# A change to a kernel

A Trainium2 kernel in Tile for eight cores. Each change is traced through the code before it is run; then its result is given, and at the end why.

## The inputs

From the reference program:

~~~python
kernel_name = 'mk_flamingo_gated_d2_seqx_r4_e2530a'
~~~

The reference program's inputs, by name, type and shape, before any split over the cores:

~~~text
x: bfloat16 [8, 112, 256]
ctx_1024: bfloat16 [8, 375, 256]
g_xattn: bfloat16 [2]
g_ffn: bfloat16 [2]
L0_xattn_Wq: bfloat16 [256, 256]
L0_xattn_Wkv: bfloat16 [256, 512]
L0_xattn_Wp: bfloat16 [256, 256]
L0_xattn_bp: bfloat16 [256]
L0_xattn_ln_g: bfloat16 [16]
L0_xattn_ln_b: bfloat16 [16]
L0_ffn_weight: bfloat16 [256, 256]
L0_ffn_aux_weight1: bfloat16 [256, 256]
L0_ffn_aux_weight2: bfloat16 [256, 256]
L0_ffn_bias: bfloat16 [256]
L1_xattn_Wq1: bfloat16 [256, 512]
L1_xattn_Wk1: bfloat16 [256, 512]
L1_xattn_Wv1: bfloat16 [256, 512]
L1_xattn_Wk2: bfloat16 [256, 512]
L1_xattn_Wv2: bfloat16 [256, 512]
L1_xattn_Wo: bfloat16 [512, 256]
L1_xattn_bo: bfloat16 [256]
L1_ffn_gate_w: bfloat16 [8, 256]
L1_ffn_gate_up_proj: bfloat16 [8, 2048, 256]
L1_ffn_down_proj: bfloat16 [8, 256, 1024]
~~~

## The kernel

This version passes the check below. Parts that the changes do not touch are left out, as marked.

~~~python
import concourse.bass as bass
from concourse import mybir
BF = mybir.dt.bfloat16
F16 = mybir.dt.float16
F32 = mybir.dt.float32
A = mybir.ActivationFunctionType
OP = mybir.AluOpType
X = mybir.AxisListType.X
GROUP = [list(range(8))]
EPS = 1e-5
ALL = ("core_a", "core_b", "hbm")
T, C = 112, 375
PARTS = ((0, 160), (160, 96))
CAP = 384
def input_shard_spec():
    return {
        "x": (ALL, None, None),
        "ctx_1024": (ALL, None, None),
        "L1_ffn_gate_up_proj": (ALL, None, None),
        "L1_ffn_down_proj": (ALL, None, None),
    }
def kernel(tc, ins, outs):
    nc = tc.nc
    out = outs[0]
    with (
        tc.sbuf_pool(name="w", bufs=1) as wp,
        tc.sbuf_pool(name="sb", bufs=1) as sp,
        tc.sbuf_pool(name="rot", bufs=3) as rp,
        tc.psum_pool(name="ps", bufs=1) as pp,
    ):
        n_ps = [0]
        def psum(tag, shape, dt=F32):
            n_ps[0] += 1
            return pp.tile(shape, dt, tag=tag, name=f"{tag}{n_ps[0]}", bufs={"s": 2, "st": 3}.get(tag, 1))
        def sb(name, shape, dt=BF):
            return sp.tile(shape, dt, name=name, tag=name)
        def load(t, src):
            nc.sync.dma_start(out=t, in_=src)
        def rows(key):
            return ins[key].rearrange("(k p) n -> p k n", p=128)
        def wload(key, n):
            t = wp.tile([128, ins[key].shape[0] // 128, n], BF, name=key + "_t", tag=key)
            load(t[:], rows(key))
            return t
        def row(ap):
            return ap.rearrange("(o n) -> o n", o=1)
        ctx_t = sb("ctx_t", [125, 3, 256])
        load(ctx_t[:], ins["ctx_1024"][0].rearrange("(c p) f -> p c f", p=125))
        wk0 = wp.tile([128, 2, 256], BF, name="wk0", tag="wk0")
# ... lines 50 to 59 left out
        wv0 = wp.tile([128, 2, 256], BF, name="wv0", tag="wv0")
# ... lines 61 to 63 left out
        load(gates[:, 2:4], row(ins["g_ffn"]))
        bias = sb("bias", [1, 3, 256])
        load(bias[:, 0, :], row(ins["L0_xattn_bp"]))
        load(bias[:, 1, :], row(ins["L1_xattn_bo"]))
        load(bias[:, 2, :], row(ins["L0_ffn_bias"]))
        wpj = wload("L0_xattn_Wp", 256)
        wk2 = wload("L1_xattn_Wk2", 512)
# ... lines 71 to 74 left out
        gun = wp.tile([128, 16, 256], BF, name="gun", tag="gun")
# ... lines 76 to 81 left out
        dnn = wp.tile([128, 2, 1024], BF, name="dnn", tag="dnn")
# ... lines 83 to 87 left out
        )
        order.__enter__()
        pool_order = tc.manual_schedule(engines={mybir.EngineType.Pool})
        pool_order.__enter__()
        ident = sb("ident", [128, 128])
        nc.gpsimd.memset(ident[:], 0.0)
        nc.gpsimd.affine_select(
            out=ident[:], in_=ident[:], compare_op=OP.not_equal, fill=1.0, base=0,
            pattern=[[-1, 128]], channel_multiplier=1,
        )
        nc.scalar.preload_act_table_set("natural_log_exp_and_others")
        identh = sb("identh", [128, 128], F16)
        epsc = sb("epsc", [128, 1], F32)
        nc.vector.memset(epsc[:], EPS)
        mhalf = sb("mhalf", [128, 1], F32)
        nc.vector.memset(mhalf[:], -0.5)
        ones = sb("ones", [128, 128])
        nc.vector.memset(ones[:], 1.0)
        p_dve = nc.vector.partition_id()
        own = bass.ds(p_dve + 256, 1)
        q_nat = sb("q_nat", [T, 16, 32], F16)
        nc.vector.memset(q_nat[:], 0.0)
        k_nat = sb("k_nat", [125, 3, 16, 32], F16)
        nc.vector.memset(k_nat[:], 0.0)
        nc.vector.memset(k_nat[:, :, :, 16:17], 0.25)
        nc.gpsimd.tensor_copy(identh[:], ident[:])
        gro = sb("gro", [1, 2, 4, 32])
        nc.gpsimd.memset(gro[:], 0.0)
        nc.gpsimd.memset(gro[:, 0, :, 16:17], 1.0)
        cen = sb("cen", [128, 2, 256])
        nc.gpsimd.memset(cen[:], -1.0 / 256)
        for k in range(2):
            nc.gpsimd.affine_select(
                out=cen[:, k, :], in_=cen[:, k, :], compare_op=OP.not_equal, fill=1.0 - 1.0 / 256, base=128 * k,
                pattern=[[-1, 256]], channel_multiplier=1,
            )
        def warm_pe(n, tag="o"):
            p = psum(tag, [128, 4, 128])
            for _ in range(n):
                nc.tensor.matmul(p[:], ident[:], ident[:].unsqueeze(1).broadcast_to([128, 4, 128]), start=True, stop=True)
        def ln_stats(src, name, on_act=False):
            st = rp.tile([T, 6], F32, tag="ln_st", name=name + "_st")
            nc.vector.bn_stats(st[:], src)
            mv = rp.tile([T, 2], F32, tag="ln_mv", name=name + "_mv")
            nc.vector.bn_aggr(mv[:], st[:])
            rs = rp.tile([T, 1], F32, tag="ln_rs", name=name + "_rs")
            ve = rp.tile([T, 1], F32, tag="ln_ve", name=name + "_ve")
            if on_act:
                nc.scalar.activation(ve[:], mv[:, 1:2], A.Ln, bias=epsc[0:T, :])
                nc.scalar.activation(rs[:], ve[:], A.Exp, scale=-0.5)
            else:
                nc.vector.tensor_scalar_add(ve[:], mv[:, 1:2], EPS)
                nc.gpsimd.tensor_tensor(rs[:], ve[:], mhalf[0:T, :], op=OP.pow)
            return mv, rs
        def transpose2(dst, src, dt, idt, tag="st"):
            p = psum(tag, [128, 2, T], dt)
            for k in range(2):
                nc.tensor.transpose(p[:, k, :], src[:, k * 128 : (k + 1) * 128], idt[0:T, 0:T])
            nc.vector.tensor_copy(dst, p[:])
        def centre(key, src, mu, eng0, eng1):
            mb = sb("mb" + key, [128, 2, 16], F16)
            eng0.tensor_scalar(mb[:], mu[:], 1.0 / 16, None, op0=OP.mult)
            wc = sb("wc" + key, [128, 2, 16, 16], F16)
            for k, eng in enumerate((eng0, eng1)):
                eng.tensor_tensor(
                    wc[:, k], src[:, k, :].rearrange("p (h d) -> p h d", d=16),
                    mb[:, k, :].unsqueeze(2).broadcast_to([128, 16, 16]), op=OP.subtract,
                )
            return wc
        def sumsq(src_ps, np_, nch, name):
            sq = sb(name + "_sq", [np_, nch, 256], F32)
            nc.scalar.activation(sq[:], src_ps, A.Square)
            ss = sb(name + "_ss", [np_, nch * 16], F32)
            nc.vector.reduce_sum(ss[:], sq[:].rearrange("p c (h d) -> p (c h) d", d=16), axis=X)
            return ss
        def rstd(ss, np_, nch, name):
            ve = sb(name + "_ve", [np_, nch * 16], F32)
            nc.scalar.activation(ve[:], ss[:], A.Ln, bias=epsc[0:np_, :], scale=1.0 / 16)
            rs = sb(name + "_rs", [np_, nch * 16], F32)
            nc.scalar.activation(rs[:], ve[:], A.Exp, scale=-0.5)
            return rs
        def head_scale(dst, src_ps, rs, np_, nch):
            for c in range(nch):
                nc.vector.tensor_tensor(
                    dst[:, c], src_ps[:, c, :].rearrange("p (h d) -> p h d", d=16),
                    rs[:, c * 16 : (c + 1) * 16].unsqueeze(2).broadcast_to([np_, 16, 16]), op=OP.mult,
                )
        wcT = sb("wcT", [128, 2, 256])
        wa1T = sb("wa1T", [128, 2, 256])
        w012 = sb("w012", [128, 2, 256])
        def fold(step, eng, tag="s"):
            lhs, rhs, dst = ((fw, cen, wcT), (fa1, wcT, wa1T), (wa1T, fa2, w012))[step]
            p = psum(tag, [128, 2, 256])
            for m in range(2):
                for k in range(2):
                    nc.tensor.matmul(
                        p[:, m, :], lhs[:, k, m * 128 : (m + 1) * 128], rhs[:, k, :], start=(k == 0), stop=(k == 1)
                    )
            eng(dst[:], p[:])
# ... lines 187 to 211 left out
        muq = sb("muq", [128, 2, 16], F32)
        nc.vector.reduce_sum(muq[:], wq[:].rearrange("p k (h d) -> p k h d", d=16), axis=X)
        xn = sb("xn", [T, 256], F16)
        nc.vector.tensor_scalar(xn[:], x_t[:], mvx[:, 0:1], rsx[:], op0=OP.subtract, op1=OP.mult)
        wqc = centre("q", wq, muq, nc.vector, nc.gpsimd)
        warm_pe(2)
        xnT = sb("xnT", [128, 2, T], F16)
        p = psum("st", [128, 2, T], F16)
        for k in range(2):
            nc.tensor.transpose(p[:, k, :], xn[:, k * 128 : (k + 1) * 128], identh[0:T, 0:T])
        ssa = sumsq(kpa[:], 125, 2, "ka")
        nc.scalar.copy(xnT[:], p[:])
        ssb = sumsq(kpb, 125, 1, "kb")
        fold(0, nc.scalar.copy, "o")
        for k in range(2):
            nc.tensor.matmul(
# ... lines 228 to 230 left out
        for z in range(2):
            nc.tensor.matmul(
                gp[:, z : z + 1], gro[:, z].rearrange("p a b -> p (a b)"), ones[0:1, 0:1], start=True, stop=True
            )
        gbk = sb("gbk", [128, 2], F32)
# ... lines 236 to 241 left out
        for c in range(3):
            for k in range(2):
                nc.tensor.matmul(
                    vpa[:, c, :] if c < 2 else vpb[:], ctxT[:, k, c * 125 : (c + 1) * 125],
                    wv0[:, k, :], start=(k == 0), stop=(k == 1),
                )
        head_scale(k_nat[:, 0:1, :, 0:16], kpa[:, 0:1, :], rsa, 125, 1)
        pf1 = []
        fold(1, lambda d, p: pf1.append((d, p)), "st")
        ssq = sumsq(qp, T, 1, "q")
        rsb = rstd(ssb, 125, 1, "kb")
        head_scale(k_nat[:, 1:2, :, 0:16], kpa[:, 1:2, :], rsa[:, 16:32], 125, 1)
        rsq = rstd(ssq, T, 1, "q")
        head_scale(k_nat[:, 2:3, :, 0:16], kpb, rsb, 125, 1)
        head_scale(q_nat[:, :, 0:16].unsqueeze(1), qp, rsq, T, 1)
        P0 = [sb(f"P0_{j}", [125, 3, 128], F16) for j in range(6)]
        P1 = [sb(f"P1_{j}", [125, 4, 128], F16) for j in range(4)]
        for t in P0 + P1:
            nc.gpsimd.memset(t[:, :, T:128], 0.0)
        identf = sb("identf", [T, T], F32)
        nc.gpsimd.tensor_copy(identf[:], ident[0:T, 0:T])
        ovf = sb("ovf", [T, 8, 256])
        nc.gpsimd.memset(ovf[:], 0.0)
        selTa = sb("selTa", [128, CAP // 128, 8, 128])
        nc.gpsimd.memset(selTa[:, :, :, T:128], 0.0)
        dgw = sb("dgw", [T, 8, 128])
        nc.gpsimd.memset(dgw[:, :, T:128], 0.0)
        slots = sb("slots", [T, 8 * T], F16)
        nc.gpsimd.iota(slots[:], [[1, 8 * T]], base=1, channel_multiplier=0, allow_small_or_imprecise_dtypes=True)
        before = sb("before", [T, T])
        rest = sb("rest", [T, T])
        for t, fill in ((before, 0.0), (rest, 1.0)):
            nc.gpsimd.memset(t[:], 1.0 - fill)
            nc.gpsimd.affine_select(
                out=t[:], in_=t[:], compare_op=OP.is_gt, fill=fill, base=0, pattern=[[1, T]], channel_multiplier=-1,
            )
        QT = sb("QT", [128, 4, T], F16)
        QM = sb("QM", [128, 4, T], F16)
        KT = sb("KT", [128, 4, C], F16)
        def affine(eng, dst, src, g):
            if eng == "v":
                nc.vector.tensor_scalar(dst, src, g[:, 0:1], g[:, 1:2], op0=OP.mult, op1=OP.add)
            else:
                nc.scalar.activation(dst, src, A.Identity, bias=g[:, 1:2], scale=g[:, 0:1])
        def k_group(i, eng):
            p = psum("st", [128, 3, 128], F16)
            for c in range(3):
                nc.tensor.transpose(
                    p[:, c, 0:125], k_nat[:, c, 4 * i : 4 * i + 4, :].rearrange("p h d -> p (h d)"), identh[0:125, 0:125]
                )
            affine(eng, KT[:, i, :].rearrange("p (c f) -> p c f", c=3), p[:, :, 0:125], gbk)
        def q_group(i):
            return q_nat[:, 4 * i : 4 * i + 4, :].rearrange("p h d -> p (h d)")
        k_group(0, "v")
        qt = psum("st", [128, 4, T], F16)
        for i in range(4):
            nc.tensor.transpose(qt[:, i, :], q_group(i), identh[0:T, 0:T])
        affine("v", QT[:], qt[:], gbq)
        k_group(1, "v")
        nc.scalar.copy(v0[:, 2, :, 0:16], vpb[:].rearrange("p (h d) -> p h d", d=16))
        nc.scalar.copy(*pf1[0])
        nc.scalar.copy(v0[:, 0:2, :, 0:16], vpa[:].rearrange("p c (h d) -> p c h d", d=16))
        o0 = psum("o", [128, 16, 17])
        def scores0(g):
            i, jj = g // 2, g % 2
            s = psum("s", [T, 2, 512])
            for j in range(2):
                r = 32 * (2 * jj + j)
                nc.tensor.matmul(
                    s[:, j, 0:C], QT[r : r + 16, i, :], KT[r : r + 16, i, :], start=True, stop=True, tile_position=(r, 0)
                )
            nc.vector.tensor_reduce(q_nat[:, 2 * g : 2 * g + 2, 16], s[:, :, 0:C], axis=X, op=OP.max, negate=True)
        def pv0(h):
            for c in range(3):
                nc.tensor.matmul(o0[:, h, :], P0[h % 6][:, c, :], v0[:, c, h, :], start=(c == 0), stop=(c == 2))
        def shifted0(h0):
            sts = [psum("st", [125, 3, T]) for _ in range(2)]
            for j in range(2):
                for c in range(3):
                    i, r = (h0 + j) // 4, 32 * ((h0 + j) % 4)
                    nc.tensor.matmul(
                        sts[j][:, c, :], KT[r : r + 17, i, c * 125 : (c + 1) * 125], QM[r : r + 17, i, :],
                        start=True, stop=True, tile_position=(r, 0),
                    )
            return sts
        def exp0(h0, sts):
            for j in range(2):
                nc.scalar.activation(P0[(h0 + j) % 6][:, :, 0:T], sts[j][:], A.Exp)
# ... lines 330 to 336 left out
        def query_group(i):
            p = psum("st", [128, T], F16)
            nc.tensor.transpose(p[:], q_group(i), identh[0:T, 0:T])
            affine("a", QM[:, i, :], p[:], gbq)
        a0 = sb("a0", [T, 256], F16)
        a0T = sb("a0T", [128, 2, T], F16)
        def heads_out(k):
            rc = sb(f"rc0_{k}", [T, 8], F32)
            nc.vector.reciprocal(rc[:], o0[0:T, 8 * k : 8 * k + 8, 16])
            ks = slice(128 * k, 128 * k + 128)
            nc.vector.tensor_tensor(
                a0[:, ks].rearrange("p (h d) -> p h d", d=16), o0[0:T, 8 * k : 8 * k + 8, 0:16],
                rc[:].unsqueeze(2).broadcast_to([T, 8, 16]), op=OP.mult,
            )
        def heads_turn(k, tag):
            p = psum(tag, [128, T], F16)
            nc.tensor.transpose(p[:], a0[:, 128 * k : 128 * k + 128], identh[0:T, 0:T])
            nc.vector.tensor_copy(a0T[:, k, :], p[:])
        query_group(0)
        for i in range(4):
            if i == 0:
                scores0(3)
            else:
                exp0(4 * i - 2, sb_prev)
            sa = shifted0(4 * i)
# ... lines 362 to 370 left out
            if i == 2:
                pj = psum("s", [T, 256])
                nc.tensor.matmul(pj[:], ones[0:1, 0:T], bias[:, 0, :], start=True, stop=False)
                fbp = psum("s", [T, 256])
                nc.tensor.matmul(fbp[:], ones[0:1, 0:T], bias[:, 2, :], start=True, stop=True)
                fbias = sb("fbias", [T, 256])
                nc.vector.tensor_copy(fbias[:], fbp[:])
# ... lines 378 to 384 left out
            if i == 2:
                heads_out(0)
        nc.tensor.matmul(pj[:], a0T[:, 0, :], wpj[:, 0, :], start=False, stop=False)
        exp0(14, sb_prev)
        nc.scalar.preload_act_table_set("exp_and_others")
        pv0(14)
        pv0(15)
        guT = wp.tile([128, 2, 2048], BF, name="guT", tag="guT")
        dnT = wp.tile([128, 8, 256], BF, name="dnT", tag="dnT")
        def gu_fill(z, q, eng, tag="s"):
            p = psum(tag, [128, 2, 2, 128], BF)
            for k in range(2):
                for i in range(2):
                    nc.tensor.transpose(p[:, k, i, :], gun[:, 8 * z + 2 * q + i, k * 128 : (k + 1) * 128], ident[:])
            c0 = z * 1024 + q * 256
            eng(guT[:, :, c0 : c0 + 256].rearrange("p k (i f) -> p k i f", i=2), p[:])
        def dn_fill(q, eng, tag="s"):
            p = psum(tag, [128, 2, 256], BF)
            for i in range(2):
                for k in range(2):
                    nc.tensor.transpose(p[:, i, k * 128 : (k + 1) * 128], dnn[:, k, (2 * q + i) * 128 : (2 * q + i + 1) * 128], ident[:])
            eng(dnT[:, 2 * q : 2 * q + 2, :], p[:])
        def k2_fill(i):
            p = psum("s", [128, C])
            for k in range(2):
                nc.tensor.matmul(p[:], wk2[:, k, i * 128 : (i + 1) * 128], ctxT[:, k, :], start=(k == 0), stop=(k == 1))
            nc.scalar.copy(KT1[:, i, 112:487], p[:])
        def v2_fill(c):
            p = psum("s", [125, 512])
            for k in range(2):
                nc.tensor.matmul(p[:], ctxT[:, k, c * 125 : (c + 1) * 125], wv2[:, k, :], start=(k == 0), stop=(k == 1))
            nc.scalar.copy(v1[:, 1 + c, :, 0:64], p[:].rearrange("p (h d) -> p h d", d=64))
        KT1 = sb("KT1", [128, 4, 487], F16)
        hpad = sb("hpad", [128, 2, 125], F16)
        nc.gpsimd.memset(hpad[:, :, 0:13], 0.0)
        PN = [sb(f"PN_{j}", [T, 2, 500], F16) for j in range(2)]
        for t in PN:
            nc.gpsimd.memset(t[:, :, 0:13], 0.0)
        v1 = sb("v1", [125, 4, 8, 65], F16)
        nc.gpsimd.memset(v1[:, :, :, 64:65], 1.0)
        gp = psum("st", [T, 4])
        nc.tensor.matmul(gp[:], ones[0:1, 0:T], gates[:], start=True, stop=True)
        tg = sb("tg", [T, 4], F32)
        nc.scalar.activation(tg[:], gp[:], A.Tanh)
        k2_fill(0)
        heads_out(1)
        heads_turn(1, "st")
        nc.tensor.matmul(pj[:], a0T[:, 1, :], wpj[:, 1, :], start=False, stop=True)
        x1b = sb("x1b", [T, 256])
        nc.vector.scalar_tensor_tensor(x1b[:], pj[:], tg[:, 0:1], x_t[:], op0=OP.mult, op1=OP.add)
        _, rs1 = ln_stats(x1b[:], "ln1")
        x1 = sb("x1", [T, 256], F32)
        nc.vector.scalar_tensor_tensor(x1[:], pj[:], tg[:, 0:1], x_t[:], op0=OP.mult, op1=OP.add)
        k2_fill(1)
        x1T = sb("x1T", [128, 2, T])
        p = psum("st", [128, 2, T], BF)
        for k in range(2):
            nc.tensor.transpose(p[:, k, :], x1b[:, k * 128 : (k + 1) * 128], ident[0:T, 0:T])
        nc.scalar.copy(x1T[:], p[:])
        pf = psum("st", [T, 256])
        for k in range(2):
            nc.tensor.matmul(pf[:], x1T[:, k, :], w012[:, k, :], start=(k == 0), stop=(k == 1))
        k2_fill(2)
        gsum = sb("gsum", [8, 1], F32)
        nc.vector.reduce_sum(gsum[:], gw[:], axis=X)
        gmean = sb("gmean", [8, 1], F32)
        nc.vector.tensor_scalar_mul(gmean[:], gsum[:], 1.0 / 256)
        th = sb("th", [T, 256], F32)
        nc.vector.scalar_tensor_tensor(th[:], pf[:], rs1[:], fbias[:], op0=OP.mult, op1=OP.add)
        nc.scalar.activation(th[:], th[:], A.Tanh)
        gwc = sb("gwc", [8, 256], F32)
        nc.vector.tensor_scalar(gwc[:], gw[:], gmean[:], None, op0=OP.subtract)
        tgh = sb("tgh", [T, 1], F32)
        nc.vector.tensor_scalar_mul(tgh[:], tg[:, 3:4], 0.5)
        k2_fill(3)
        for c in range(3):
            v2_fill(c)
        x2 = sb("x2", [T, 256], F32)
        nc.vector.scalar_tensor_tensor(x2[:], th[:], tg[:, 2:3], x1[:], op0=OP.mult, op1=OP.add)
        mv2, rs2 = ln_stats(x2[:], "ln2")
        h2 = sb("h2", [T, 256], F16)
        nc.vector.tensor_scalar(h2[:], x2[:], mv2[:, 0:1], rs2[:], op0=OP.subtract, op1=OP.mult)
        transpose2(hpad[:, :, 13:125], h2[:], F16, identh)
        QT1 = sb("QT1", [128, 4, T], F16)
        for h in range(2):
            for w, scale in ((wq1, True), (wk1, False)):
                p = psum("st", [128, 2, T])
                for i in range(2):
# ... lines 473 to 477 left out
                if scale:
                    nc.scalar.mul(QT1[:, 2 * h : 2 * h + 2, :], p[:], 0.125)
                else:
                    nc.vector.tensor_copy(KT1[:, 2 * h : 2 * h + 2, 0:T], p[:])
        def own_values():
            p = psum("o", [125, 512])
            for k in range(2):
                nc.tensor.matmul(p[:], hpad[:, k, :], wv1[:, k, :], start=(k == 0), stop=(k == 1))
            return lambda: nc.scalar.copy(v1[:, 0, :, 0:64], p[:].rearrange("p (h d) -> p h d", d=64))
        gwcT = sb("gwcT", [128, 2, 8], F32)
        def gate_weights():
            p = psum("st", [128, 2, 8])
            for k in range(2):
                nc.tensor.transpose(p[:, k, :], gwc[:, k * 128 : (k + 1) * 128], identf[0:8, 0:8])
            nc.scalar.copy(gwcT[:], p[:])
        a1 = sb("a1", [T, 8, 64], F16)
        o1 = {}
        def scores1(i):
            s = psum("s", [T, 2, 512])
            for j in range(2):
                nc.tensor.matmul(
                    s[:, j, 0:487], QT1[64 * j : 64 * j + 64, i, :], KT1[64 * j : 64 * j + 64, i, :],
                    start=True, stop=True, tile_position=(64 * j, 0),
                )
            return s
        def max1(i, s):
            m = [rp.tile([T, 1], F32, tag=f"nm{j}", name=f"nm{i}_{j}") for j in range(2)]
            for j in range(2):
                nc.vector.tensor_reduce(m[j][:], s[:, j, 0:487], axis=X, op=OP.max, negate=True)
            return m
        def exp1(i, s, m):
            for j in range(2):
                nc.scalar.activation(PN[i % 2][:, j, 13:500], s[:, j, 0:487], A.Exp, bias=m[j][:])
        def tr1(h):
            st = psum("st", [125, 4, T], F16)
            for c in range(4):
                nc.tensor.transpose(st[:, c, :], PN[h // 2 % 2][:, h % 2, 125 * c : 125 * c + 125], identh[0:T, 0:T])
            return st
        def evac1(h, st, eng):
            eng(P1[h % 4][:, :, 0:T], st[:])
        def pv1(h):
            half = h // 4
            if half not in o1:
                o1[half] = psum("o", [128, 4, 65])
            for c in range(4):
                nc.tensor.matmul(o1[half][:, h % 4, :], P1[h % 4][:, c, :], v1[:, c, h, :], start=(c == 0), stop=(c == 3))
            if h % 4 == 3:
                rc = rp.tile([T, 4], F32, tag="rc1", name=f"rc1_{half}")
                nc.vector.reciprocal(rc[:], o1[half][0:T, :, 64])
                nc.vector.tensor_tensor(
                    a1[:, 4 * half : 4 * half + 4, :], o1[half][0:T, :, 0:64],
                    rc[:].unsqueeze(2).broadcast_to([T, 4, 64]), op=OP.mult,
                )
        def tr_pair(i):
            return [tr1(2 * i + j) for j in range(2)]
        def evac_pair(i, ts):
            for j in range(2):
                evac1(2 * i + j, ts[j], nc.vector.tensor_copy)
        def pv_pair(i):
            pv1(2 * i)
            pv1(2 * i + 1)
        a1T = sb("a1T", [128, 4, T], F16)
        def a1_turn(half):
            pa = psum("st", [128, 2, T], F16)
            for i in range(2):
                h = 4 * half + 2 * i
                nc.tensor.transpose(pa[:, i, :], a1[:, h : h + 2, :].rearrange("p h d -> p (h d)"), identh[0:T, 0:T])
            nc.vector.tensor_copy(a1T[:, 2 * half : 2 * half + 2, :], pa[:])
        s0, s1 = scores1(0), scores1(1)
        own_v = own_values()
        warm_pe(4, "st")
        m0, m1 = max1(0, s0), max1(1, s1)
        exp1(0, s0, m0)
        exp1(1, s1, m1)
        s2 = scores1(2)
        m2 = max1(2, s2)
        own_v()
        t0 = tr_pair(0)
        evac_pair(0, t0)
        exp1(2, s2, m2)
        s3 = scores1(3)
        m3 = max1(3, s3)
        t1 = tr_pair(1)
        evac_pair(1, t1)
        pv_pair(0)
        exp1(3, s3, m3)
        silu = nc.scalar.preload_act_table_set("silu_and_others")
        t2 = tr_pair(2)
        pv_pair(1)
        evac_pair(2, t2)
        pj = psum("s", [T, 256])
        nc.tensor.matmul(pj[:], ones[0:1, 0:T], bias[:, 1, :], start=True, stop=False)
        t3 = tr_pair(3)
        evac_pair(3, t3)
        pv_pair(2)
        a1_turn(0)
        pv_pair(3)
        for k in range(2):
            nc.tensor.matmul(pj[:], a1T[:, k, :], wo[:, k, :], start=False, stop=False)
        gate_weights()
        gu_fill(0, 0, nc.scalar.copy)
        a1_turn(1)
        gu_fill(0, 1, nc.scalar.copy, "o")
        for k in range(2, 4):
            nc.tensor.matmul(pj[:], a1T[:, k, :], wo[:, k, :], start=False, stop=(k == 3))
        gu_fill(1, 0, nc.scalar.copy)
        x3 = sb("x3", [T, 256], F32)
        nc.vector.scalar_tensor_tensor(x3[:], pj[:], tg[:, 1:2], x2[:], op0=OP.mult, op1=OP.add)
        x3T = sb("x3T", [128, 2, T], F32)
        p = psum("st", [128, 2, T])
        for k in range(2):
            nc.tensor.transpose(p[:, k, :], x3[:, k * 128 : (k + 1) * 128], identf[:])
        nc.scalar.copy(x3T[:], p[:])
        warm_pe(2)
        mv3, rs3 = ln_stats(x3[:], "ln3")
        lg = psum("st", [T, 8])
        for k in range(2):
            nc.tensor.matmul(lg[:], x3T[:, k, :], gwcT[:, k, :], start=(k == 0), stop=(k == 1))
        pay = sb("pay", [T, 264])
        nc.vector.tensor_scalar(pay[:, 0:256], x3[:], mv3[:, 0:1], rs3[:], op0=OP.subtract, op1=OP.mult)
        m8 = sb("m8", [T, 8], F32)
        nc.vector.max(m8[:], lg[:])
        nc.vector.tensor_scalar(pay[:, 256:264], lg[:], m8[:, 1:2], None, op0=OP.is_ge)
        pool_order.__exit__(None, None, None)
        toks = sb("toks", [T, 8, 264])
        with tc.collective(replica_groups=GROUP, shared_outs=[toks[:]], sems=1) as cc:
# ... lines 604 to 606 left out
        nmid = sb("nmid", [T, 1], F32)
        nc.vector.tensor_scalar(nmid[:], m8[:, 0:1], m8[:, 1:2], -0.5, op0=OP.add, op1=OP.mult)
        nmr = sb("nmr", [T, 1], F32)
        nc.vector.tensor_scalar(nmr[:], nmid[:], rs3[:], None, op0=OP.mult)
        lt = sb("lt", [T, 8], F32)
        nc.scalar.activation(lt[:], lg[:], A.Tanh, bias=nmr[:], scale=rs3[:])
        keep = sb("keep", [T, 8], F32)
        nc.vector.tensor_scalar(keep[:], pay[:, 256:264], tgh[:], None, op0=OP.mult)
        cw = sb("cw", [T, 8], F32)
        engs = (nc.scalar.copy, nc.vector.tensor_copy)
        for n, (z, q) in enumerate(((1, 1), (0, 2), (1, 2), (0, 3), (1, 3))):
            gu_fill(z, q, engs[n % 2])
        for q in range(4):
            dn_fill(q, engs[q % 2])
        incl = sb("incl", [T, 8])
        nc.vector.tensor_tensor_scan(
            incl[:], ones[0:T, 0:8], toks[:, :, own].rearrange("p r o -> p (r o)"), 0.0, op0=OP.mult, op1=OP.add
        )
        ppos = psum("st", [T, 8])
        nc.tensor.matmul(ppos[:], before[:], incl[:], start=True, stop=False)
        nc.tensor.matmul(ppos[:, 1:8], rest[:], incl[:, 0:7], start=False, stop=True)
        pcnt = psum("st", [T, 1])
        nc.tensor.matmul(pcnt[:], ones[0:T, 0:T], incl[:, 7:8], start=True, stop=True)
        posk = sb("posk", [T, 8], F32)
        nc.vector.scalar_tensor_tensor(
            posk[:].unsqueeze(2), ppos[:].unsqueeze(2), 1.0, toks[:, :, own], op0=OP.add, op1=OP.mult
        )
        ysend = [sb(f"ysend{h}", [T, 8, n]) for h, (_, n) in enumerate(PARTS)]
        cnt = sb("cnt", [1, 1], mybir.dt.int32)
        REGS = [mybir.EngineType.PE, mybir.EngineType.Activation, mybir.EngineType.DVE]
        def expert_pass(key, base, cap, main):
            tag = "st" if main else "s"
            nch = cap // 128
            hi = [max(0, min(nch, -(-(T * (r + 1) - base) // 128))) for r in range(8)]
            sel = sb("sel" + key, [T, 8, cap])
            xs = [psum("s", [128, 512]) for _ in range(2)]
            ranks = [r for r in range(7, -1, -1) if hi[r]]
            for r in ranks:
                n = 128 * hi[r]
                nc.vector.tensor_scalar(
                    sel[:, r, 0:n], slots[:, base : base + n], posk[:, r : r + 1], None, op0=OP.is_equal
                )
                for k in range(2):
# ... lines 650 to 653 left out
            xg = [sb(f"xg{k}{key}", [128, cap]) for k in range(2)]
            nc.scalar.copy(xg[0][:], xs[0][:, 0:cap])
            nc.vector.tensor_copy(xg[1][:], xs[1][:, 0:cap])
            if main:
                nc.vector.scalar_tensor_tensor(cw[:], lt[:], 1.0, keep[:], op0=OP.add, op1=OP.mult)
            selT = selTa if main else sb("selT" + key, [128, nch, 8, 128])
            def turn(c):
                p = psum("o" if main else "s", [128, 8, T], BF)
                lo = min(r for r in ranks if hi[r] > c)
                for r in range(lo, 8):
                    nc.tensor.transpose(p[:, r, :], sel[:, r, 128 * c : 128 * c + 128], ident[0:T, 0:T])
                def evac():
                    mid = max(lo + 1, 5)
                    nc.scalar.copy(selT[:, c, lo:mid, 0:T], p[:, lo:mid, :])
                    if mid < 8:
                        nc.vector.tensor_copy(selT[:, c, mid:8, 0:T], p[:, mid:8, :])
                return evac
            turned = turn(0) if main else None
            act = sb("act" + key, [128, 8, cap])
            for it in range(8):
# ... lines 674 to 681 left out
                sg = rp.tile([128, 512], BF, tag="sg", name=f"sg{key}_{it}")
# ... lines 683 to 694 left out
            def down(c, y, its):
                for it in its:
                    nc.tensor.matmul(
                        y[:], act[:, it, 128 * c : 128 * c + 128], dnT[:, it, :], start=(it == 0), stop=(it == 7)
                    )
            def down_evac(c, y):
                (nc.vector.tensor_copy if c % 2 else nc.scalar.copy)(ys[:, c, :], y[:])
# ... lines 702 to 723 left out
            def back(h, y, r0, ranks_cs):
                for r, cs in ranks_cs:
                    for c in cs:
                        if c < hi[r]:
                            nc.tensor.matmul(
                                y[:, r - r0, :], selT[:, c, r, :], ys[:, c, PARTS[h][0] : sum(PARTS[h])],
                                start=(c == 0), stop=(c == hi[r] - 1),
                            )
            def back_evac(h, y, r0):
                dst = ysend[h][:, r0 : r0 + 2, :]
                if T * (r0 + 2) <= CAP:
                    nc.scalar.copy(dst, y[0:T])
                else:
                    nc.vector.tensor_tensor(dst, y[0:T], ovf[:, r0 : r0 + 2, PARTS[h][0] : sum(PARTS[h])], op=OP.add)
            every = range(nch)
            first = [(r0, psum("st", [128, 2, PARTS[0][1]])) for r0 in (0, 2, 4)]
            for r0, y in first:
                back(0, y, r0, [(r0, every), (r0 + 1, every)] if r0 == 0 else [(r0, range(nch - 1))])
            for r0, y in first:
                if r0:
# ... lines 744 to 749 left out
        nc.vector.tensor_copy(cnt[:], pcnt[0:1, :])
        expert_pass("a", 0, CAP, True)
        yrecv = [sb(f"yrecv{h}", [T, 8, n]) for h, (_, n) in enumerate(PARTS)]
        fin = [sb(f"fin{h}", [T, n]) for h, (_, n) in enumerate(PARTS)]
        full = sb("full", [T, 8, 256])
        dsts = [full[:, :, c0 : c0 + n] for c0, n in PARTS]
        with tc.collective(replica_groups=GROUP, shared_outs=[t[:] for t in yrecv] + dsts, sems=4) as cc:
            sems = list(cc.sems)
# ... lines 758 to 760 left out
            ]
            for h, (c0, n) in enumerate(PARTS):
                cc.wait_inc(sems[h], incs[h], acquire=[yrecv[h][:]])
                if h == 0:
                    warm_pe(2)
                yo = psum("st", [128, n])
                for e in range(8):
                    nc.tensor.matmul(yo[:], dgw[:, e, :], yrecv[h][:, e, :], start=(e == 0), stop=(e == 7))
                nc.vector.tensor_tensor(fin[h][:], yo[0:T], x3[:, c0 : c0 + n], op=OP.add)
                incs.append(
                    cc.remote_dma_broadcast_einops(dsts[h], fin[h][:], remote_sem=sems[2 + h], repeat="R p f -> S p R f")
                )
            for h in range(2):
                cc.wait_inc(sems[2 + h], incs[2 + h], acquire=[dsts[h]])
        nc.sync.dma_start(out=out[:, :, :].rearrange("r p f -> p r f"), in_=full[:])
        order.__exit__(None, None, None)
~~~

## The check

Each version is built for the chip and then run in the instruction-level simulator with its race detector on. The run must end, and the outputs must be finite and agree with the reference within bounds. A version can fail by a data race, a semaphore race, a deadlock, NaN or inf, wrong values, a read of memory that it has not written, or a refusal by the build. The simulator fills memory that was never written with NaN and refuses most reads of bytes that still belong to an earlier tile. Tile gives a tile its slot at its first write; tiles of one tag take their slots in the order in which the code first writes them, while other ready work may be reordered; a deadlock over slots is found when the kernel is built.

## Change 1, to the kernel above

~~~diff
--- before.py
+++ after.py
@@ -29,9 +29,13 @@
         tc.psum_pool(name="ps", bufs=1) as pp,
     ):
         n_ps = [0]
+        wide = tc.psum_pool(name="wide", bufs=1)
+        s_pool = [(wide.__enter__(), 2)]
         def psum(tag, shape, dt=F32):
             n_ps[0] += 1
-            return pp.tile(shape, dt, tag=tag, name=f"{tag}{n_ps[0]}", bufs={"s": 2, "st": 3}.get(tag, 1))
+            pool = s_pool[0][0] if tag == "s" else pp
+            bufs = {"s": s_pool[0][1], "st": 3}.get(tag, 1)
+            return pool.tile(shape, dt, tag=tag, name=f"{tag}{n_ps[0]}", bufs=bufs)
         def sb(name, shape, dt=BF):
             return sp.tile(shape, dt, name=name, tag=name)
         def load(t, src):
@@ -99,8 +103,6 @@
         identh = sb("identh", [128, 128], F16)
         epsc = sb("epsc", [128, 1], F32)
         nc.vector.memset(epsc[:], EPS)
-        mhalf = sb("mhalf", [128, 1], F32)
-        nc.vector.memset(mhalf[:], -0.5)
         ones = sb("ones", [128, 128])
         nc.vector.memset(ones[:], 1.0)
         p_dve = nc.vector.partition_id()
@@ -131,13 +133,12 @@
             mv = rp.tile([T, 2], F32, tag="ln_mv", name=name + "_mv")
             nc.vector.bn_aggr(mv[:], st[:])
             rs = rp.tile([T, 1], F32, tag="ln_rs", name=name + "_rs")
-            ve = rp.tile([T, 1], F32, tag="ln_ve", name=name + "_ve")
             if on_act:
+                ve = rp.tile([T, 1], F32, tag="ln_ve", name=name + "_ve")
                 nc.scalar.activation(ve[:], mv[:, 1:2], A.Ln, bias=epsc[0:T, :])
                 nc.scalar.activation(rs[:], ve[:], A.Exp, scale=-0.5)
             else:
-                nc.vector.tensor_scalar_add(ve[:], mv[:, 1:2], EPS)
-                nc.gpsimd.tensor_tensor(rs[:], ve[:], mhalf[0:T, :], op=OP.pow)
+                nc.gpsimd.tensor_scalar(rs[:], mv[:, 1:2], EPS, -0.5, op0=OP.add, op1=OP.pow)
             return mv, rs
         def transpose2(dst, src, dt, idt, tag="st"):
             p = psum(tag, [128, 2, T], dt)
@@ -255,7 +256,7 @@
         head_scale(k_nat[:, 2:3, :, 0:16], kpb, rsb, 125, 1)
         head_scale(q_nat[:, :, 0:16].unsqueeze(1), qp, rsq, T, 1)
         P0 = [sb(f"P0_{j}", [125, 3, 128], F16) for j in range(6)]
-        P1 = [sb(f"P1_{j}", [125, 4, 128], F16) for j in range(4)]
+        P1 = [sb(f"P1_{j}", [125, 4, 128], F16) for j in range(8)]
         for t in P0 + P1:
             nc.gpsimd.memset(t[:, :, T:128], 0.0)
         identf = sb("identf", [T, T], F32)
@@ -397,18 +398,18 @@
                 for i in range(2):
                     nc.tensor.transpose(p[:, k, i, :], gun[:, 8 * z + 2 * q + i, k * 128 : (k + 1) * 128], ident[:])
             c0 = z * 1024 + q * 256
-            eng(guT[:, :, c0 : c0 + 256].rearrange("p k (i f) -> p k i f", i=2), p[:])
+            return lambda: eng(guT[:, :, c0 : c0 + 256].rearrange("p k (i f) -> p k i f", i=2), p[:])
         def dn_fill(q, eng, tag="s"):
             p = psum(tag, [128, 2, 256], BF)
             for i in range(2):
                 for k in range(2):
                     nc.tensor.transpose(p[:, i, k * 128 : (k + 1) * 128], dnn[:, k, (2 * q + i) * 128 : (2 * q + i + 1) * 128], ident[:])
-            eng(dnT[:, 2 * q : 2 * q + 2, :], p[:])
+            return lambda: eng(dnT[:, 2 * q : 2 * q + 2, :], p[:])
         def k2_fill(i):
             p = psum("s", [128, C])
             for k in range(2):
                 nc.tensor.matmul(p[:], wk2[:, k, i * 128 : (i + 1) * 128], ctxT[:, k, :], start=(k == 0), stop=(k == 1))
-            nc.scalar.copy(KT1[:, i, 112:487], p[:])
+            return lambda: nc.scalar.copy(KT1[:, i, 112:487], p[:])
         def v2_fill(c):
             p = psum("s", [125, 512])
             for k in range(2):
@@ -417,16 +418,16 @@
         KT1 = sb("KT1", [128, 4, 487], F16)
         hpad = sb("hpad", [128, 2, 125], F16)
         nc.gpsimd.memset(hpad[:, :, 0:13], 0.0)
-        PN = [sb(f"PN_{j}", [T, 2, 500], F16) for j in range(2)]
+        PN = [sb(f"PN_{j}", [T, 500], F16) for j in range(8)]
         for t in PN:
-            nc.gpsimd.memset(t[:, :, 0:13], 0.0)
+            nc.gpsimd.memset(t[:, 0:13], 0.0)
         v1 = sb("v1", [125, 4, 8, 65], F16)
         nc.gpsimd.memset(v1[:, :, :, 64:65], 1.0)
         gp = psum("st", [T, 4])
         nc.tensor.matmul(gp[:], ones[0:1, 0:T], gates[:], start=True, stop=True)
         tg = sb("tg", [T, 4], F32)
         nc.scalar.activation(tg[:], gp[:], A.Tanh)
-        k2_fill(0)
+        k2_fill(0)()
         heads_out(1)
         heads_turn(1, "st")
         nc.tensor.matmul(pj[:], a0T[:, 1, :], wpj[:, 1, :], start=False, stop=True)
@@ -435,7 +436,10 @@
         _, rs1 = ln_stats(x1b[:], "ln1")
         x1 = sb("x1", [T, 256], F32)
         nc.vector.scalar_tensor_tensor(x1[:], pj[:], tg[:, 0:1], x_t[:], op0=OP.mult, op1=OP.add)
-        k2_fill(1)
+        k2_fill(1)()
+        wide.__exit__(None, None, None)
+        narrow = tc.psum_pool(name="narrow", bufs=1)
+        s_pool[0] = (narrow.__enter__(), 4)
         x1T = sb("x1T", [128, 2, T])
         p = psum("st", [128, 2, T], BF)
         for k in range(2):
@@ -444,7 +448,7 @@
         pf = psum("st", [T, 256])
         for k in range(2):
             nc.tensor.matmul(pf[:], x1T[:, k, :], w012[:, k, :], start=(k == 0), stop=(k == 1))
-        k2_fill(2)
+        k2_2 = k2_fill(2)
         gsum = sb("gsum", [8, 1], F32)
         nc.vector.reduce_sum(gsum[:], gw[:], axis=X)
         gmean = sb("gmean", [8, 1], F32)
@@ -452,11 +456,17 @@
         th = sb("th", [T, 256], F32)
         nc.vector.scalar_tensor_tensor(th[:], pf[:], rs1[:], fbias[:], op0=OP.mult, op1=OP.add)
         nc.scalar.activation(th[:], th[:], A.Tanh)
+        k2_2()
         gwc = sb("gwc", [8, 256], F32)
         nc.vector.tensor_scalar(gwc[:], gw[:], gmean[:], None, op0=OP.subtract)
         tgh = sb("tgh", [T, 1], F32)
         nc.vector.tensor_scalar_mul(tgh[:], tg[:, 3:4], 0.5)
-        k2_fill(3)
+        k2_fill(3)()
+        gwcT = sb("gwcT", [128, 2, 8], F32)
+        p = psum("st", [128, 2, 8])
+        for k in range(2):
+            nc.tensor.transpose(p[:, k, :], gwc[:, k * 128 : (k + 1) * 128], identf[0:8, 0:8])
+        nc.scalar.copy(gwcT[:], p[:])
         for c in range(3):
             v2_fill(c)
         x2 = sb("x2", [T, 256], F32)
@@ -484,58 +494,41 @@
             for k in range(2):
                 nc.tensor.matmul(p[:], hpad[:, k, :], wv1[:, k, :], start=(k == 0), stop=(k == 1))
             return lambda: nc.scalar.copy(v1[:, 0, :, 0:64], p[:].rearrange("p (h d) -> p h d", d=64))
-        gwcT = sb("gwcT", [128, 2, 8], F32)
-        def gate_weights():
-            p = psum("st", [128, 2, 8])
-            for k in range(2):
-                nc.tensor.transpose(p[:, k, :], gwc[:, k * 128 : (k + 1) * 128], identf[0:8, 0:8])
-            nc.scalar.copy(gwcT[:], p[:])
         a1 = sb("a1", [T, 8, 64], F16)
         o1 = {}
-        def scores1(i):
-            s = psum("s", [T, 2, 512])
-            for j in range(2):
-                nc.tensor.matmul(
-                    s[:, j, 0:487], QT1[64 * j : 64 * j + 64, i, :], KT1[64 * j : 64 * j + 64, i, :],
-                    start=True, stop=True, tile_position=(64 * j, 0),
-                )
-            return s
-        def max1(i, s):
-            m = [rp.tile([T, 1], F32, tag=f"nm{j}", name=f"nm{i}_{j}") for j in range(2)]
-            for j in range(2):
-                nc.vector.tensor_reduce(m[j][:], s[:, j, 0:487], axis=X, op=OP.max, negate=True)
-            return m
-        def exp1(i, s, m):
-            for j in range(2):
-                nc.scalar.activation(PN[i % 2][:, j, 13:500], s[:, j, 0:487], A.Exp, bias=m[j][:])
-        def tr1(h):
-            st = psum("st", [125, 4, T], F16)
+        fills = [lambda e, z=z, q=q: gu_fill(z, q, e) for q in range(4) for z in range(2)]
+        fills += [lambda e, q=q: dn_fill(q, e) for q in range(4)]
+        def scores1(h):
+            i, r = h // 2, 64 * (h % 2)
+            s = psum("s", [T, 512])
+            nc.tensor.matmul(
+                s[:, 0:487], QT1[r : r + 64, i, :], KT1[r : r + 64, i, :], start=True, stop=True, tile_position=(r, 0)
+            )
+            m = sb(f"nm{h}", [T, 1], F32)
+            nc.vector.tensor_reduce(m[:], s[:, 0:487], axis=X, op=OP.max, negate=True)
+            return s, m
+        def exp1(h, s, m):
+            nc.scalar.activation(PN[h][:, 13:500], s[:, 0:487], A.Exp, bias=m[:])
+        def tr1(h, tag):
+            st = psum(tag, [125, 4, T], F16)
             for c in range(4):
-                nc.tensor.transpose(st[:, c, :], PN[h // 2 % 2][:, h % 2, 125 * c : 125 * c + 125], identh[0:T, 0:T])
+                nc.tensor.transpose(st[:, c, :], PN[h][:, 125 * c : 125 * c + 125], identh[0:T, 0:T])
             return st
         def evac1(h, st, eng):
-            eng(P1[h % 4][:, :, 0:T], st[:])
+            eng(P1[h][:, :, 0:T], st[:])
         def pv1(h):
             half = h // 4
             if half not in o1:
-                o1[half] = psum("o", [128, 4, 65])
+                o1[half] = psum("s" if half else "o", [128, 4, 65])
             for c in range(4):
-                nc.tensor.matmul(o1[half][:, h % 4, :], P1[h % 4][:, c, :], v1[:, c, h, :], start=(c == 0), stop=(c == 3))
-            if h % 4 == 3:
-                rc = rp.tile([T, 4], F32, tag="rc1", name=f"rc1_{half}")
-                nc.vector.reciprocal(rc[:], o1[half][0:T, :, 64])
-                nc.vector.tensor_tensor(
-                    a1[:, 4 * half : 4 * half + 4, :], o1[half][0:T, :, 0:64],
-                    rc[:].unsqueeze(2).broadcast_to([T, 4, 64]), op=OP.mult,
-                )
-        def tr_pair(i):
-            return [tr1(2 * i + j) for j in range(2)]
-        def evac_pair(i, ts):
-            for j in range(2):
-                evac1(2 * i + j, ts[j], nc.vector.tensor_copy)
-        def pv_pair(i):
-            pv1(2 * i)
-            pv1(2 * i + 1)
+                nc.tensor.matmul(o1[half][:, h % 4, :], P1[h][:, c, :], v1[:, c, h, :], start=(c == 0), stop=(c == 3))
+        def heads_out1(half):
+            rc = rp.tile([T, 4], F32, tag="rc1", name=f"rc1_{half}")
+            nc.vector.reciprocal(rc[:], o1[half][0:T, :, 64])
+            nc.vector.tensor_tensor(
+                a1[:, 4 * half : 4 * half + 4, :], o1[half][0:T, :, 0:64],
+                rc[:].unsqueeze(2).broadcast_to([T, 4, 64]), op=OP.mult,
+            )
         a1T = sb("a1T", [128, 4, T], F16)
         def a1_turn(half):
             pa = psum("st", [128, 2, T], F16)
@@ -543,44 +536,46 @@
                 h = 4 * half + 2 * i
                 nc.tensor.transpose(pa[:, i, :], a1[:, h : h + 2, :].rearrange("p h d -> p (h d)"), identh[0:T, 0:T])
             nc.vector.tensor_copy(a1T[:, 2 * half : 2 * half + 2, :], pa[:])
-        s0, s1 = scores1(0), scores1(1)
+        sm = [scores1(h) for h in range(4)]
         own_v = own_values()
-        warm_pe(4, "st")
-        m0, m1 = max1(0, s0), max1(1, s1)
-        exp1(0, s0, m0)
-        exp1(1, s1, m1)
-        s2 = scores1(2)
-        m2 = max1(2, s2)
-        own_v()
-        t0 = tr_pair(0)
-        evac_pair(0, t0)
-        exp1(2, s2, m2)
-        s3 = scores1(3)
-        m3 = max1(3, s3)
-        t1 = tr_pair(1)
-        evac_pair(1, t1)
-        pv_pair(0)
-        exp1(3, s3, m3)
+        ts = []
+        for h in range(8):
+            exp1(h, *sm[h])
+            if h == 1:
+                own_v()
+            if h < 4:
+                sm.append(scores1(h + 4))
+            if h < 3:
+                ts.append(tr1(h, "st"))
+            elif h > 3:
+                ts.append(tr1(h - 1, "s"))
+        for h in range(3):
+            evac1(h, ts[h], nc.vector.tensor_copy)
+        ts.append(tr1(7, "st"))
+        pj = psum("st", [T, 256])
+        nc.tensor.matmul(pj[:], ones[0:1, 0:T], bias[:, 1, :], start=True, stop=False)
+        for h in range(3, 5):
+            evac1(h, ts[h], nc.vector.tensor_copy)
+        for h in range(5, 8):
+            evac1(h, ts[h], nc.scalar.copy)
         silu = nc.scalar.preload_act_table_set("silu_and_others")
-        t2 = tr_pair(2)
-        pv_pair(1)
-        evac_pair(2, t2)
-        pj = psum("s", [T, 256])
-        nc.tensor.matmul(pj[:], ones[0:1, 0:T], bias[:, 1, :], start=True, stop=False)
-        t3 = tr_pair(3)
-        evac_pair(3, t3)
-        pv_pair(2)
+        for h in range(4):
+            pv1(h)
+        heads_out1(0)
+        pv1(4)
+        pv1(5)
         a1_turn(0)
-        pv_pair(3)
+        pv1(6)
+        pv1(7)
+        heads_out1(1)
         for k in range(2):
             nc.tensor.matmul(pj[:], a1T[:, k, :], wo[:, k, :], start=False, stop=False)
-        gate_weights()
-        gu_fill(0, 0, nc.scalar.copy)
+        fills.pop(0)(nc.scalar.copy)()
         a1_turn(1)
-        gu_fill(0, 1, nc.scalar.copy, "o")
+        fills.pop(0)(nc.scalar.copy)()
         for k in range(2, 4):
             nc.tensor.matmul(pj[:], a1T[:, k, :], wo[:, k, :], start=False, stop=(k == 3))
-        gu_fill(1, 0, nc.scalar.copy)
+        late = fills.pop(0)(nc.scalar.copy)
         x3 = sb("x3", [T, 256], F32)
         nc.vector.scalar_tensor_tensor(x3[:], pj[:], tg[:, 1:2], x2[:], op0=OP.mult, op1=OP.add)
         x3T = sb("x3T", [128, 2, T], F32)
@@ -588,7 +583,7 @@
         for k in range(2):
             nc.tensor.transpose(p[:, k, :], x3[:, k * 128 : (k + 1) * 128], identf[:])
         nc.scalar.copy(x3T[:], p[:])
-        warm_pe(2)
+        late()
         mv3, rs3 = ln_stats(x3[:], "ln3")
         lg = psum("st", [T, 8])
         for k in range(2):
@@ -614,10 +609,8 @@
         nc.vector.tensor_scalar(keep[:], pay[:, 256:264], tgh[:], None, op0=OP.mult)
         cw = sb("cw", [T, 8], F32)
         engs = (nc.scalar.copy, nc.vector.tensor_copy)
-        for n, (z, q) in enumerate(((1, 1), (0, 2), (1, 2), (0, 3), (1, 3))):
-            gu_fill(z, q, engs[n % 2])
-        for q in range(4):
-            dn_fill(q, engs[q % 2])
+        for n in range(7):
+            fills.pop(0)(engs[n % 2])()
         incl = sb("incl", [T, 8])
         nc.vector.tensor_tensor_scan(
             incl[:], ones[0:T, 0:8], toks[:, :, own].rearrange("p r o -> p (r o)"), 0.0, op0=OP.mult, op1=OP.add
@@ -627,6 +620,8 @@
         nc.tensor.matmul(ppos[:, 1:8], rest[:], incl[:, 0:7], start=False, stop=True)
         pcnt = psum("st", [T, 1])
         nc.tensor.matmul(pcnt[:], ones[0:T, 0:T], incl[:, 7:8], start=True, stop=True)
+        for fill in fills:
+            fill(nc.scalar.copy)()
         posk = sb("posk", [T, 8], F32)
         nc.vector.scalar_tensor_tensor(
             posk[:].unsqueeze(2), ppos[:].unsqueeze(2), 1.0, toks[:, :, own], op0=OP.add, op1=OP.mult
@@ -774,3 +769,4 @@
                 cc.wait_inc(sems[2 + h], incs[2 + h], acquire=[dsts[h]])
         nc.sync.dma_start(out=out[:, :, :].rearrange("r p f -> p r f"), in_=full[:])
         order.__exit__(None, None, None)
+        narrow.__exit__(None, None, None)
~~~

### Trace

1. Hunks in the diff's order.
- `psum`: tag "s" moves from `pp` into a pool `wide` (2 slots), swapped later; "st" (3) and "o" (1) stay in `pp`.
- `mhalf` goes; `ln_stats` uses one Pool `tensor_scalar` with add then pow; `ve` exists only on the `on_act` branch.
- `P1`: 4 to 8 tiles, [125, 4, 128] F16.
- `gu_fill`, `dn_fill`, `k2_fill` return their evacuation as a lambda.
- `PN`: 2 tiles [T, 2, 500] become 8 of [T, 500].
- After `k2_fill(1)()`: `wide` exits and `narrow` opens, "s" with 4 slots.
- `k2_2` evacuates after the tanh; the `gwcT` transposes move up, in "st".
- `scores1`, `exp1`, `tr1`, `evac1`, `pv1` work per head; `heads_out1` is split off; `o1[1]` goes to "s".
- The attention schedule is rewritten; `pj` goes to "st"; `fills` holds 12 lambdas; `late` delays one copy; three `warm_pe` or `gate_weights` calls go.
- 7 fills follow the collective, the rest follow `pcnt`; `narrow` exits last.

2. PSUM space. The Trainium skill's PSUM page gives 8 banks of 2 KiB per partition. "st" takes 3 and "o" 1. In `wide`, `scores0` writes [T, 2, 512] F32 = 4096 B, two banks, twice: 4. Sum 8. In `narrow`, the printed "s" tiles are [T, 512] F32 (2048 B), [125, 512], [128, 375], [128, 4, 65] = 1040 B, [125, 4, T] F16 = 896 B, gu [128, 2, 2, 128] BF = 1024 B and dn 1024 B, one bank each: 4 slots, 4 banks, sum 8. Inside `expert_pass`, `xs` is [128, 512], one bank, and `turn` is 8·112·2 = 1792 B. The gate and up tiles lie in lines 674 to 681, left out, so their shape is not judged. The printed shapes fit exactly.

3. Does a `wide` tile live past `wide.__exit__`? The first `pj` is last read by the `x1` line, before the exit. `fbp` was copied into `fbias` at i == 2. `k2_fill(0)()` and `k2_fill(1)()` run their copies at once. Later `pj` is a new tile from `psum("st", [T, 256])`. Nothing printed reads a `wide` tile after the exit, and Tile orders the new owner's first write behind the old accessors. PE's first `narrow` write is `k2_fill(2)`; it needs the `x1` op on DVE and the k2_1 copy on ACT, both earlier in their streams. PSUM pools open and close as a stack: `wide` out, `narrow` in, `narrow` out while `pp` is still open. Closed.

4. `ln_stats`: `nc.gpsimd.tensor_scalar(rs[:], mv[:, 1:2], EPS, -0.5, op0=OP.add, op1=OP.pow)`. Both operands are SBUF F32 [T, 1], so no PSUM reaches Pool. The value is (var + EPS)^-0.5, as before. Pow already ran on Pool as `tensor_tensor`; whether the scalar form takes it the Trainium skill does not say. `mhalf` has no other printed user. A small risk stays.

5. `k2_fill(2)` holds one "s" slot until `k2_2()`. ACT order: x1T copy, tanh, k2_2, k2_3, gwcT, three v2 copies. The tanh needs `pf`, whose matmuls wait for the x1T copy, earlier on ACT. PE order: x1T transposes, pf, k2_2, k2_3, gwc transposes, v2. "s" tiles: k2_2, k2_3, v2_0, v2_1 fill four slots; v2_2 takes the slot freed by k2_2. No circle.

6. `gwcT` earlier: it reads `gwc`, written by DVE just above, and `identf[0:8, 0:8]`, written by Pool before the attention. "st" at that point holds x1T's p, pf and this tile, three slots. `lg` reads `gwcT` far later. Closed by the `tensor_scalar` on `gwc`, printed ahead of the transposes.

7. Slots in the head loop. `sm` for heads 0 to 3 takes all four "s" slots. h = 0: `exp1(0)` frees one; `scores1(4)` takes it; `tr1(0, "st")`. h = 1: `exp1(1)`, `own_v()`, `scores1(5)`, `tr1(1, "st")`. h = 2: `scores1(6)`, `tr1(2, "st")`; "st" is full. h = 3: `exp1(3)`, `scores1(7)`, no transpose. h = 4: `exp1(4)` frees its slot, `tr1(3, "s")`. h = 7: `exp1(7)`, `tr1(6, "s")`; the four "s" slots hold ts[3] to ts[6]. DVE has only eight maxima meanwhile, each behind its own matmul, and ACT has only exps and `own_v`. PE's `scores1(4)` waits on `exp1(0)`, which needs max 0 only.

8. Is the index right? `ts` receives heads 0, 1, 2, then 3 to 6 at h = 4 to 7, then 7 by `ts.append(tr1(7, "st"))`. So ts[h] is head h in every `evac1`.

9. After the loop: PE wants "st" for `tr1(7)`. DVE's `evac1(0)` frees it and is written first. `pj` takes the slot of ts[1]. DVE evacuates 3 and 4, ACT 5, 6, 7. `o1[0]` in "o" needs `own_v`, done on ACT after `exp1(1)`. `o1[1]` in "s" needs `evac1(3)` on DVE, which waits only for `tr1(3)`. `a1_turn(0)` takes the slot of ts[2]; `heads_out1(0)` precedes its transposes. `a1_turn(1)` takes the slot of ts[7], freed by ACT's `evac1(7)`. Its matmuls into `pj` follow. No wait points to a later instruction on the same queue. x3T's p takes the slot of `a1_turn(0)`, and `lg` another.

10. Read before write? `PN[h]`: Pool clears columns 0:13, `exp1` writes 13:500; `tr1` reads 4·125 = 500 columns. `P1[h]`: Pool clears T:128 on all tiles in `P0 + P1`, `evac1` writes 0:T; `pv1` reads all 128. `v1[:, 0]` is written by `own_v`, columns 64:65 by Pool. All bytes covered.

11. PSUM collisions and flags. `scores1` alternates row tiles 0 and 64, each head in its own tile, so two row tiles never hold one live bank. In `pv1` four groups share a bank, each finishing before the next `start`; the PSUM page says `first_mm` clears bits, not data, so finished sums stay. `pj` accumulates alone in its bank from the bias matmul to k = 3. Closed.

12. Fills. Order: (0,0), (1,0), (0,1), (1,1), (0,2), (1,2), (0,3), (1,3), dn0 to dn3 = 12. Three pops, seven pops, two left (dn2, dn3), run by `for fill in fills`. Default arguments bind z and q. All of `guT` and `dnT` are written before `expert_pass("a", ...)`. `late()` runs after the x3T copy; its "s" slot is one of four. At `ppos` and `pcnt`, "st" also holds `lg`, three in all; they are freed by `posk`, `cnt` and `lt`. The dn fills use "s". No cycle.

13. SBUF growth: P1 adds 4·1024 B, PN adds 8000 − 4000 B, and eight `nm` tiles are tiny. About 8 KiB; the total cannot be formed from the printed lines.

14. Weighing. No certain fault is found. The riskiest new access is the first `narrow` write over the old `wide` banks, closed by `k2_fill(1)()` and the `x1` line before the exit. What remains open is the unprinted gate/up tile shape, then the Pool scalar pow. The forecast is a pass.

Verdict before the run: it passes the check (chance of passing: 77 in 100).

### Result

The version was refused by the build.

~~~text
AssertionError: tensor_scalar on nc.gpsimd: op0=add and op1=pow must each be one of bypass, add, subtract, mult, max, min, is_equal, is_gt, is_ge, is_le, is_lt, the Pool engine's TENSOR_SCALAR op set (neuron-cc: NCC_IXCG966 "Instruction engine check failed (Pool)"; a bit-vector op pair is a Vector-engine-only form there, NCC_IBIR766). not_equal and the bit-vector ops run on nc.vector.tensor_scalar; divide, pow, mod and abs_max on neither engine's tensor_scalar
~~~

## Trying a fix

Step 4 of the trace already named this risk: whether Pool's scalar form takes pow. The message answers it: op0=add is in the Pool TENSOR_SCALAR set, op1=pow is not, and pow runs on neither engine's tensor_scalar. The repair needs the tensor_tensor form with the mhalf operand and the DVE add into ve.

~~~diff
--- before.py
+++ after.py
@@ -104,4 +104,6 @@
         epsc = sb("epsc", [128, 1], F32)
         nc.vector.memset(epsc[:], EPS)
+        mhalf = sb("mhalf", [128, 1], F32)
+        nc.vector.memset(mhalf[:], -0.5)
         ones = sb("ones", [128, 128])
         nc.vector.memset(ones[:], 1.0)
@@ -134,10 +136,11 @@
             nc.vector.bn_aggr(mv[:], st[:])
             rs = rp.tile([T, 1], F32, tag="ln_rs", name=name + "_rs")
+            ve = rp.tile([T, 1], F32, tag="ln_ve", name=name + "_ve")
             if on_act:
-                ve = rp.tile([T, 1], F32, tag="ln_ve", name=name + "_ve")
                 nc.scalar.activation(ve[:], mv[:, 1:2], A.Ln, bias=epsc[0:T, :])
                 nc.scalar.activation(rs[:], ve[:], A.Exp, scale=-0.5)
             else:
-                nc.gpsimd.tensor_scalar(rs[:], mv[:, 1:2], EPS, -0.5, op0=OP.add, op1=OP.pow)
+                nc.vector.tensor_scalar_add(ve[:], mv[:, 1:2], EPS)
+                nc.gpsimd.tensor_tensor(rs[:], ve[:], mhalf[0:T, :], op=OP.pow)
             return mv, rs
         def transpose2(dst, src, dt, idt, tag="st"):
~~~

The three patched places restore the form that passed before, so the refused instruction is gone and every rs still holds (var + EPS)^-0.5. The added space for mhalf is tiny. The refusal came early in the build, so it may have hidden a fault in the new pools, in the slot order of the head loop, or in an s tile of the left-out lines that spans two banks. Those risks are moderate. Chance of passing: 72 in 100.

The patched version passed the check.

The run confirms that restoring the split form lets the version build and pass; it was not run on a chip. The patch cures the fault: the refused instruction is gone. It gives up the fused add and pow, so the Vector add, `ve` and `mhalf` return. "The repair needs the tensor_tensor form" is too strong, since the `on_act` branch also computes this value. The forecast's two-bank `s` tile was a guess at left-out lines.

## Why change 1 failed

The deciding rule comes from the message: on the Pool engine both ops of a `tensor_scalar` must come from a fixed list, and legality in one instruction form does not carry over to another. Before the change these lines were protected by their split: the Vector engine did the add, and Pool took the power from two tensor inputs, with the exponent held in a tile.

On a chip. The build refuses this version, so no program exists and nothing reaches a chip.

The trace in hindsight. Step 4 quoted the right line and saw the open question, but left it as "a small risk". It checked the operands and the arithmetic, which do not decide whether the form is legal. The exact rule came only with the message.

The printed code held a warning: the passing kernel kept a [128, 1] tile filled with -0.5 and a separate Vector add merely to feed `pow`, a roundabout shape that hints the scalar form was unavailable. No other Pool `tensor_scalar` is printed: the one printed call of `centre` passes `nc.vector` as `eng0`, whose `tensor_scalar` uses `mult` alone.

Step 14 ranked this point behind an unseen gate/up tile shape, and named the `narrow` takeover as riskiest. The PSUM bank count of step 2, the slot order of steps 7 and 9 and the fill count of 12 in step 12 hold, and the patched version passed with those parts unchanged.

To carry over. When a change puts a `tensor_scalar` on the Pool engine, newly written, moved there or fused from two instructions, check each of `op0` and `op1` against the ops that this form allows there; a `pow` that builds as `tensor_tensor` on Pool does not show that the scalar form builds.
